# A change to a kernel

A Trainium2 kernel in raw Bass. Each change is traced through the code before it is run; then its result is given, and at the end why.

## The inputs

From the reference program:

~~~python
kernel_name = 'mk_seq_postln_d1_jaxref_r4_9fa705'
~~~

The reference program's inputs, by name, type and shape:

~~~text
L0_attn_x: float32 [8, 1024, 256]
L0_attn_w_qkv: float32 [768, 256]
L0_attn_b_qkv: float32 [768]
L0_attn_w_lepe: float32 [256, 1, 3]
L0_attn_b_lepe: float32 [256]
L0_ffn_k0: bool [512, 1024]
L0_ffn_k1: bool [1024, 1024]
L0_ffn_k2: bool [1024, 256]
L0_ffn_s0: float32 []
L0_ffn_s1: float32 []
L0_ffn_s2: float32 []
~~~

## The kernel

This version passes the check below. Parts that the changes do not touch are left out, as marked.

~~~python
from contextlib import ExitStack
import numpy as np
import concourse.bass as bass
from concourse import mybir
ALU = mybir.AluOpType
ACT = mybir.ActivationFunctionType
AXIS_XY = mybir.AxisListType.XY
F32 = mybir.dt.float32
BF16 = mybir.dt.bfloat16
F16 = mybir.dt.float16
U8 = mybir.dt.uint8
P = 128
NB, N, C = 8, 1024, 256
H, D = 16, 16
F = 1024
T = N // P
KC = C // P
KF = F // P
PAIRS = H // 2
RING = 4
LEAD = 3
PARTS = 3
STACK = 6 * D
Q_PART = (0, 0, 0, 1, 1, 2)
K_PART = (0, 1, 2, 0, 1, 0)
EPS = 1e-5
H_SCALE = 2.0 ** 11
Y0_SCALE = 2.0 ** 6
# ... lines 29 to 34 stand in the diff
LOAD = 16 * 9
PROJ = ("qA", "qB", "kA", "kB")
def b_units(kind):
    ffn, proj = kind not in ("start", "first"), kind not in ("last", "end")
    l0 = lambda th: [("L0", th, u) for u in range(4)]
    l1 = lambda th: [("L1", th, u) for u in range(4)]
    order = [("hT", 0), ("hT", 1), ("proj", 0), ("proj", 1), *l0(0), *l1(0), ("proj", 2), ("proj", 3),
             *l0(1), ("L2", 0), *l1(1), ("V", 0), ("V", 1), ("L2", 1)]
    return [u for u in order if (proj if u[0] in ("proj", "V") else ffn)]
def has_scores(kind, j, kt):
    return kind != "last" or (j + 1) * T + kt + LEAD < PAIRS * T
def has_max_rows(kind, j):
    return kind != "last" or j < PAIRS - 1
def o_rows_pair(kind, j, kt):
    if kt == 2 and j != PAIRS // 2 and not (j == 0 and kind == "first"):
# ... lines 50 to 56 stand in the diff
            n = 2 if u[0] == "S" else 1
            ring = double if n == 2 else single
            yield u, ring[used[n] % len(ring)]
            used[n] += 1
    def stage_b(extra=()):
        n = 0
        for i, u in enumerate(b_units(kind)):
            yield u, ((0, 1), (2, 3), (4, 5))[n % 3]
            n += 1
            if i == 1:
# ... lines 67 to 73 stand in the diff
    for first in (0, PAIRS // 2):
        order = []
        for j in range(first, first + PAIRS // 2):
            for kt in range(T):
                for h in range(2):
                    if has_scores(kind, j, kt):
                        order.append(("S", j, kt, h))
                    order += [("T", j, kt, h, half) for half in range(2)]
                if o_rows_pair(kind, j, kt) is not None:
                    order.append(("O rows", j - 1))
                if kt == 5 and has_max_rows(kind, j):
# ... lines 85 to 91 stand in the diff
           "O rows": ("dve", "dve"), "max rows": ("dve", "dve")}
class Units:
    BANKS = 7
    def __init__(self, psum, full, free):
        self.psum, self.full, self.free = psum, full, free
        self.bank, self.nth, self.before, self.total = {}, {}, {}, {}
        left = {}
        for kind, previous in (("start", None), ("first", "start"), ("mid", "first"), ("last", "mid"),
                               ("end", "last")):
            count = dict.fromkeys([("full", "act"), ("full", "dve"), ("free", "act"), ("free", "dve")], 0)
            user = dict(left.get(previous, {}))
            waited = {"act": -NB * N, "dve": -NB * N}
            for u, banks in plan_units(kind):
                first, last = READERS[u[0]]
# ... lines 106 to 109 left out
                count["full", first] += 1
                count["free", last] += 1
# ... lines 112 to 130 left out
    def half(self, kind, unit, i):
# ... lines 132 to 139 left out
    def wait_free(self, eng, kind, b, unit, source=None):
# ... lines 141 to 154 left out
def wait(eng, sem, value):
    if isinstance(value, int) and value <= 0:
        return
    eng.wait_ge(sem, value)
def wait_apart(eng, sem, value, long_over):
# ... lines 160 to 162 left out
    eng.wait_ge(sem, value)
# ... lines 164 to 168 left out
def build(nc, x, xT, wT, b_qk, b_v, w_lepe, b_lepe, cos, sin, k0, k1, k2, s0, s1, s2, out):
    with ExitStack() as ctx:
        def sb(name, shape, dt):
            return ctx.enter_context(nc.sbuf_tensor(name, shape, dt))
        def sem(name):
            return ctx.enter_context(nc.semaphore(name))
        q_scratch = nc.dram_tensor("q_scratch", [NB, PARTS, 2, P, N], BF16)
        k_scratch = nc.dram_tensor("k_scratch", [NB, PARTS, 2, P, N], BF16)
        q_stack = sb("q_stack", [P, RING, 2 * N], BF16)
        k_stack = sb("k_stack", [P, RING, 2 * N], BF16)
# ... lines 179 to 182 left out
        attn = sb("attn", [P, T, C], F32)
        hres = sb("hres", [P, T, C], F32)
        probs = sb("probs", [P, 4, N], F32)
        wT_sb = sb("wT_sb", [P, KC, 3 * C], F32)
        w0 = sb("w0", [P, KC, F], F16)
        w1 = sb("w1", [P, KF, F], F16)
        w2 = sb("w2", [P, KF, C], F16)
        rope = sb("rope", [P, 2, N], F32)
        cos_sb, sin_sb = rope[:, 0], rope[:, 1]
        work = sb("work", [P, 4, N], F32)
        parts = sb("parts", [P, PARTS, N], BF16)
        hT = sb("hT", [P, 2, KC, N], F16)
        h0T = sb("h0T", [P, 2, KF, N // 2], F16)
        h1T = sb("h1T", [P, 2, KF, N // 2], F16)
        o_sb = sb("o_sb", [P, 512], F32)
        lepe_rows = sb("lepe_rows", [P, 5, C], F32)
        ident = sb("ident", [P, P], F32)
        ident16 = sb("ident16", [P, P], BF16)
        bias_qk = sb("bias_qk", [P, 4], F32)
# ... lines 202 to 210 left out
        ln_consts = sb("ln_consts", [P, T, 4], F32)
        rstd = sb("rstd", [P, T], F32)
        shift = sb("shift", [P, T], F32)
        s_in = sb("s_in", [P, 3], F32)
# ... lines 215 to 222 stand in the diff
        unit_banks = ctx.enter_context(nc.psum_tensor("unit_banks", [P, Units.BANKS, 512], F32))
# ... lines 224 to 230 stand in the diff
        stack_loaded = [sem(f"stack_loaded{i}") for i in range(RING)]
        max_loaded = sem("max_loaded")
        edges_loaded = sem("edges_loaded")
        scratch_written = sem("scratch_written")
        out_stored = sem("out_stored")
        pool_setup = sem("pool_setup")
        dve_setup = sem("dve_setup")
        weights_ready = sem("weights_ready")
        max_split = sem("max_split")
        pv_done = sem("pv_done")
        o_copied = sem("o_copied")
        v_copied = sem("v_copied")
        reciprocal_done = sem("reciprocal_done")
        attn_written = sem("attn_written")
        sum_ready = sem("sum_ready")
        lepe_done = sem("lepe_done")
        elu_done = sem("elu_done")
        split_done = sem("split_done")
        ln_stats = sem("ln_stats")
        ln_scale = sem("ln_scale")
        ln_done = sem("ln_done")
        hi_ready = sem("hi_ready")
        units = Units(unit_banks, unit_full, unit_free)
# ... lines 254 to 259 stand in the diff
                r = j % RING
                cols = slice(j * 2 * N, (j + 1) * 2 * N)
                for blk, part in enumerate(Q_PART):
                    sp.dma_start(q_stack[blk * D:(blk + 1) * D, r], q_rows[b, part * D:(part + 1) * D, cols])\
                      .then_inc(stack_loaded[r], 16)
                for blk, n in ((0, 3), (3, 2), (5, 1)):
                    sp.dma_start(k_stack[blk * D:(blk + n) * D, r], k_rows[b, 0:n * D, cols])\
                      .then_inc(stack_loaded[r], 16)
            def load_max(kind, b, j):
                units.wait_read(sp, kind, b, ("max rows", j))
                for p in range(PARTS):
                    sp.dma_start(q_stack[STACK + p:STACK + p + 1, (j + 1) % RING].rearrange("o (r q) -> o r q", q=P),
                                 max_rows[p * 2 * T:(p + 1) * 2 * T, :]).then_inc(max_loaded, 16)
            def load_edges(kind, b):
                units.wait_read(sp, kind, b, ("V", 1))
                sp.dma_start(v_ext[1:P, 0, :], v_ext[0:P - 1, T, :]).then_inc(edges_loaded, 16)
                sp.dma_start(v_ext[0:P - 1, T + 1, :], v_ext[1:P, 1, :]).then_inc(edges_loaded, 16)
# ... lines 277 to 291 stand in the diff
            sp.dma_start(k1_u8, k1.rearrange("(k p) n -> p k n", p=P)).then_inc(k_loaded, 16)
# ... lines 293 to 303 stand in the diff
                        load_edges(kind, b)
                        if kind == "first":
                            units.wait_full(sp, kind, b, ("V", 1))
                            sp.dma_start(xT_sb[:], xT[2]).then_inc(xT_loaded, 16)
                        else:
                            units.wait_full(sp, kind, b, ("V", 1))
                            sp.dma_start(xT_sb[:], xT[b + 2]).then_inc(xT_loaded, 16)
                    if kind != "last" or j < PAIRS - 1:
                        load_max(kind, b, j)
                    if j == 6 and kind != "first":
                        store_out(b - 1)
                    if kind == "last" and j + RING >= PAIRS:
                        continue
                    units.wait_full(sp, kind, b, ("T", j, T - 1, 1, 1))
# ... lines 318 to 324 stand in the diff
            sp.wait_ge(out_stored, 16 * (NB + 1))
        @block.tensor
        def _(pe):
            def scores(kind, b, unit, j, t, h):
                r = j % RING
                units.wait_free(pe, kind, b, unit)
                for half in range(2):
                    last = nc.tensor.matmul(units.half(kind, unit, half),
                                            q_stack[0:STACK, r, h * N + t * P:h * N + (t + 1) * P],
                                            k_stack[0:STACK, r, h * N + half * 512:h * N + (half + 1) * 512],
                                            start=True, stop=True)
                last.then_inc(units.full_sem(unit), 1)
            def scores_T(kind, b, j, kt, h):
                r, rows = j % RING, STACK + PARTS
                for half in range(2):
                    unit = ("T", j, kt, h, half)
                    units.wait_free(pe, kind, b, unit)
                    nc.tensor.matmul(units.half(kind, unit, 0),
                                     k_stack[0:rows, r, h * N + kt * P:h * N + (kt + 1) * P],
                                     q_stack[0:rows, r, h * N + half * 512:h * N + (half + 1) * 512],
                                     start=True, stop=True).then_inc(units.full_sem(unit), 1)
            def weighted_v(kind, b, j, kt, part):
# ... lines 347 to 354 left out
                for parity in range(2):
                    for h in range(2):
# ... lines 357 to 359 left out
                        last = nc.tensor.matmul(o[:, 2 * part:2 * part + 2, :], v_pair[:, j % RING, kt, h, :],
# ... lines 361 to 363 left out
                if part == 1:
                    last.then_inc(pv_done, 1)
            def max_rows_T(kind, b, j):
                unit = ("max rows", j)
                wait(pe, max_split, b * (PAIRS * MAX_OPS) + (j + 2) * MAX_OPS)
                units.wait_free(pe, kind, b, unit)
                nc.tensor.transpose(units.half(kind, unit, 0).bitcast(BF16)[:, 0:P], max_parts[:], ident16[:])\
                  .then_inc(units.full_sem(unit), 1)
            def o_rows(kind, b, j):
# ... lines 373 to 375 left out
                for blk in range(4):
                    last = nc.tensor.transpose(units.half(kind, unit, 0)[:, blk * P:(blk + 1) * P],
                                               o_sb[:, blk * P:(blk + 1) * P], ident[:])
                last.then_inc(units.full_sem(unit), 1)
            def project(kind, b, ct):
                unit = ("proj", ct)
                units.wait_free(pe, kind, b, unit)
                for half in range(2):
                    for kc in range(KC):
                        last = nc.tensor.matmul(units.half(kind, unit, half),
# ... lines 386 to 388 left out
                last.then_inc(units.full_sem(unit), 1)
            def project_v(kind, b, half):
                unit = ("V", half)
                units.wait_free(pe, kind, b, unit)
                for t in range(4):
                    for kc in range(KC):
                        col = (4 * half + t) * P
                        last = nc.tensor.matmul(units.half(kind, unit, t // 2)[:, t % 2 * C:(t % 2 + 1) * C], xT_sb[:, kc, col:col + P],
                                                wT_sb[:, kc, 2 * C:3 * C], start=kc == 0, stop=kc == KC - 1)
                last.then_inc(units.full_sem(unit), 1)
            def transpose_h(kind, b, kc):
                unit = ("hT", kc)
                units.wait_free(pe, kind, b, unit)
                for t in range(T):
                    last = nc.tensor.transpose(units.half(kind, unit, t // 4)[:, t % 4 * P:(t % 4 + 1) * P], hres[:, t, kc * P:(kc + 1) * P], ident[:])
                last.then_inc(units.full_sem(unit), 1)
            def hidden(kind, b, layer, th, u):
                unit = (layer, th, u)
                tiles = KC if layer == "L0" else KF
                for k in range(tiles):
# ... lines 409 to 413 left out
                    for i in range(2):
                        m = (2 * u + i) * P
                        for part in range(2):
# ... lines 417 to 420 left out
                            last = nc.tensor.matmul(units.half(kind, unit, i), w, a,
                                                    start=k == 0 and part == 0,
                                                    stop=k == tiles - 1 and part == 1)
                last.then_inc(units.full_sem(unit), 1)
            def ffn_out(kind, b, th):
                unit = ("L2", th)
                units.wait_free(pe, kind, b, unit, ("L1", th, 3))
                for t in range(4):
                    for k in range(KF):
                        for part in range(2):
                            last = nc.tensor.matmul(units.half(kind, unit, t // 2)[:, t % 2 * C:(t % 2 + 1) * C],
# ... lines 432 to 434 left out
                last.then_inc(units.full_sem(unit), 1)
            def stage_b(kind, b, after_unit):
                for n, unit in enumerate(b_units(kind)):
                    if unit == ("hT", 0):
                        pe.wait_ge(ln_done, b * (2 * T) - T)
                    if unit == ("proj", 0):
                        pe.wait_ge(xT_loaded, b * 16 + 32 if kind != "start" else 16)
                    if unit[0] == "proj":
                        project(kind, b, unit[1])
                    elif unit[0] == "V":
                        project_v(kind, b, unit[1])
                    elif unit[0] == "hT":
                        transpose_h(kind, b, unit[1])
                    elif unit[0] == "L2":
                        ffn_out(kind, b, unit[1])
                    else:
                        hidden(kind, b, *unit)
                    if n in after_unit:
# ... lines 453 to 470 stand in the diff
                        stage_b(kind, b, {0: lambda: [weighted_v(kind, b, j - 1, T - 1, part) for part in range(2)],
                                          1: lambda: o_rows(kind, b, j - 1)})
                    for kt in range(T):
                        ahead = j * T + kt + T + LEAD
                        if kt == 0:
                            pe.wait_ge(max_loaded, b * (PAIRS * 48) + (j + 1) * 48)
                        if ahead % T == 0 and has_scores(kind, j, kt):
                            n = ahead // T
                            pe.wait_ge(stack_loaded[n % RING], stack_uses(b, n))
                        for h in range(2):
                            if has_scores(kind, j, kt):
                                scores(kind, b, ("S", j, kt, h), ahead // T, ahead % T, h)
# ... lines 483 to 485 left out
                            elif j != PAIRS // 2 and not (j == 0 and kind == "first"):
# ... lines 487 to 497 left out
        def _(act):
# ... lines 499 to 515 left out
            def copy_v(b, j):
                if not (isinstance(b, int) and b == 0 and j < RING):
                    act.wait_ge(pv_done, b * (PAIRS * T) + (j - RING + 1) * T)
                nc.scalar.activation(v_pair[:, j % RING, :, :, 0:D],
                                     v_ext[:, 1:T + 1, 2 * D * j:2 * D * (j + 1)]
                                     .rearrange("p t (h d) -> p t h d", d=D), ACT.Copy).then_inc(v_copied, 1)
            def tail(kind, b, j):
                copy_o(kind, b, j)
                n = j + RING
                if n < PAIRS:
                    copy_v(b, n)
                elif kind != "last":
                    if j == RING:
                        units.wait_read(act, kind, b, ("V", 1))
                    copy_v(b + 1, n - PAIRS)
# ... lines 531 to 544 stand in the diff
                units.wait_full(act, kind, b, unit)
                s = units.both(kind, unit)
                if unit[0] == "hT":
                    ins = nc.scalar.activation(hT[:, 0, unit[1], :].rearrange("p (a n) -> p a n", a=2), s,
                                               ACT.Copy, scale=H_SCALE)
                else:
                    u = unit[2]
                    dst = h0T if unit[0] == "L0" else h1T
                    ins = nc.scalar.activation(dst[:, 0, 2 * u:2 * u + 2, :], s, ACT.Relu)
                ins.then_inc(hi_ready, 1)
            def stage_b(kind, b, after_unit):
                for n, unit in enumerate(b_units(kind)):
                    if unit[0] == "proj":
                        elu_inputs(kind, b, unit[1])
                    elif unit[0] in ("hT", "L0", "L1"):
                        high_part(kind, b, unit)
                    if n in after_unit:
                        after_unit[n]()
            def normalise(m2, which, t):
                if t == 0:
# ... lines 565 to 571 stand in the diff
            for j in range(RING):
                copy_v(0, j)
            def iteration(kind, b):
                for j in range(PAIRS):
                    if j == PAIRS // 2:
                        stage_b(kind, b, {0: lambda: tail(kind, b, j - 1)})
                    for kt in range(T):
                        for h in range(2):
                            exp_probs(kind, b, j, kt, h)
                        if kt == 0 and j == 0 and kind != "first":
# ... lines 582 to 591 stand in the diff
                    copy_v(b, RING - 1)
            over_batches(act, iteration)
            tail_of_previous("end", NB)
            for t in range(T):
                normalise(2 * NB - 2, 0, t)
            stage_b("end", NB, {})
            for t in range(T):
                normalise(2 * NB - 2, 1, t)
        @block.vector
        def _(dve):
            def row_max(kind, b, unit, parity, t, h):
                units.wait_full(dve, kind, b, unit)
                nc.vector.reduce_max(maxima[:, parity, h * T + t:h * T + t + 1], units.both(kind, unit), AXIS_XY)\
                  .then_inc(units.free_sem(unit), 1)
            def split_max(kind, b, j, last_unit):
                units.wait_read(dve, kind, b, last_unit)
                n = b * (PAIRS * MAX_OPS) + (j + 1) * MAX_OPS
                m = maxima[:, (j + 1) % 2]
                part = [max_parts[:, i * 2 * T:(i + 1) * 2 * T] for i in range(PARTS)]
                nc.vector.tensor_scalar(part[0], m, -1.0, None, ALU.mult).then_inc(max_split, 1)
                dve.wait_ge(max_split, n + 1)
                nc.vector.scalar_tensor_tensor(max_rest[:], m, -1.0, part[0], ALU.mult, ALU.subtract)\
                  .then_inc(max_split, 1)
                dve.wait_ge(max_split, n + 2)
                nc.vector.tensor_copy(part[1], max_rest[:]).then_inc(max_split, 1)
                dve.wait_ge(max_split, n + 3)
                nc.vector.tensor_tensor(part[2], max_rest[:], part[1], ALU.subtract).then_inc(max_split, 1)
            def copy_max_rows(kind, b, j):
                unit = ("max rows", j)
                units.wait_full(dve, kind, b, unit)
                wait(dve, max_loaded, b * (PAIRS * 48) + (j + 1) * 48)
                nc.vector.tensor_copy(max_rows[:], units.half(kind, unit, 0).bitcast(BF16)[:, 0:P])\
                  .then_inc(units.free_sem(unit), 1)
            def normalise_o(kind, b, j, pair):
                unit = ("O rows", j)
                units.wait_full(dve, kind, b, unit)
                o = units.half(kind, unit, 0).rearrange("p (g c) -> p g c", c=32)
# ... lines 629 to 632 left out
                nc.vector.tensor_tensor(attn[:, :, 2 * D * pair:2 * D * (pair + 1)]
                                        .rearrange("p t (h d) -> p t h d", d=D),
                                        o[:, :, 0:D].rearrange("p (t h) d -> p t h d", h=2),
                                        rden[:].rearrange("p (t h) -> p t h", h=2).unsqueeze(3)
                                        .to_broadcast([P, T, 2, D]), ALU.mult)\
# ... lines 638 to 645 stand in the diff
                s = units.both(kind, unit)
                if unit[0] == "hT":
                    hi, lo = (hT[:, i, unit[1], :].rearrange("p (a n) -> p a n", a=2) for i in range(2))
                    ins = nc.vector.scalar_tensor_tensor(lo, s, H_SCALE, hi, ALU.mult, ALU.subtract)
                else:
                    u = unit[2]
                    dst = h0T if unit[0] == "L0" else h1T
                    ins = nc.vector.scalar_tensor_tensor(dst[:, 1, 2 * u:2 * u + 2, :],
                                                         s, 0.0, dst[:, 0, 2 * u:2 * u + 2, :], ALU.max, ALU.subtract)
                ins.then_inc(units.free_sem(unit), 1)
            def v_out(kind, b, half):
                unit = ("V", half)
                units.wait_full(dve, kind, b, unit)
                if half == 0 and kind != "start":
                    dve.wait_ge(v_copied, b * PAIRS + PAIRS)
                    dve.wait_ge(lepe_done, b * LEPE_OPS + LEPE_OPS)
                nc.vector.tensor_tensor(v_ext[:, 1 + 4 * half:5 + 4 * half, :].rearrange("p (a t) c -> p a t c", a=2),
                                        units.both(kind, unit).rearrange("p a (t c) -> p a t c", c=C),
                                        lepe_rows[:, 4:5].unsqueeze(1).to_broadcast([P, 2, 2, C]), ALU.add)\
                  .then_inc(units.free_sem(unit), 1)
            def ffn_residual(kind, b, th):
# ... lines 667 to 669 left out
                nc.vector.scalar_tensor_tensor(h, units.both(kind, unit).rearrange("p a (t c) -> p a t c", c=C),
                                               out_scale, h, ALU.mult, ALU.add).then_inc(units.free_sem(unit), 1)
            def stage_b(kind, b, after_unit):
                n = 0
                for i, unit in enumerate(b_units(kind)):
                    if unit[0] == "V":
                        v_out(kind, b, unit[1])
                    elif unit[0] == "L2":
                        ffn_residual(kind, b, unit[1])
                    elif unit[0] == "proj":
                        elu(kind, b, unit)
                    else:
                        low_part(kind, b, unit, n)
                        n += 1
                    if i in after_unit:
                        after_unit[i]()
            def ln_tile(m2, which, t):
                nc.vector.bn_stats(stats[:, t, :], hres[:, t, :]).then_inc(ln_stats, 1)
                if t == T - 1:
                    for i in range(T):
# ... lines 690 to 699 stand in the diff
                steps[0] += 1
                ins.then_inc(weights_ready, 1)
                dve.wait_ge(weights_ready, steps[0])
            then(nc.vector.tensor_scalar(s_sign[:], s_in[:], 0.0, 2.0, ALU.is_ge, ALU.mult))
            then(nc.vector.tensor_scalar(s_sign[:], s_sign[:], -1.0, None, ALU.add))
            then(nc.vector.tensor_scalar(s_work[:, 0:1], s_sign[:, 0:1], 2.0 * Y0_SCALE / H_SCALE, None, ALU.mult))
            then(nc.vector.tensor_scalar(s_work[:, 1:2], s_sign[:, 1:2], 2.0 * Y1_SCALE / Y0_SCALE, None, ALU.mult))
            then(nc.vector.tensor_scalar(s_work[:, 2:3], s_work[:, 1:2], -0.5, None, ALU.mult))
            then(nc.vector.tensor_tensor(s_work[:, 3:4], s_in[:, 0:1], s_sign[:, 0:1], ALU.mult))
            then(nc.vector.tensor_tensor(s_work[:, 4:5], s_in[:, 1:2], s_sign[:, 1:2], ALU.mult))
# ... lines 710 to 727 stand in the diff
                        stage_b(kind, b, {1: lambda: normalise_o(kind, b, j - 1, j - 1)})
                    for kt in range(T):
                        ahead = j * T + kt + T + LEAD
                        if kt == 5 and has_max_rows(kind, j):
                            split_max(kind, b, j, ("S", j, 4, 1))
                        if kt == 6 and has_max_rows(kind, j):
                            copy_max_rows(kind, b, j)
                        if has_scores(kind, j, kt):
                            for h in range(2):
                                row_max(kind, b, ("S", j, kt, h), (ahead // T) % 2, ahead % T, h)
                        if kt == 2 and j == 0 and kind != "first":
# ... lines 739 to 744 stand in the diff
                            ln_tile(b * 2 - 2, 0, kt)
                        if j == 4 and kind != "first":
                            if kt == 0:
# ... lines 748 to 754 left out
            stage_b("end", NB, {})
            units.wait_read(dve, "end", NB, ("L2", 1))
            for t in range(T):
                ln_tile(2 * NB - 2, 1, t)
        @block.gpsimd
# ... lines 760 to 768 stand in the diff
                    n[0] += 1
                    ins.then_inc(split_done, 1)
                    if before_dma:
# ... lines 772 to 792 stand in the diff
                n = [0]
                tmp = work[:, 0:2].rearrange("p a (t c) -> p (a t) c", c=C)
                row = lambda i: lepe_rows[:, i].unsqueeze(1).to_broadcast([P, T, C])
                def step(ins):
                    n[0] += 1
                    ins.then_inc(lepe_done, 1)
                    pool.wait_ge(lepe_done, b * LEPE_OPS + n[0])
                pool.wait_ge(x_loaded, b * 16 + 16)
                pool.wait_ge(edges_loaded, b * 32 + 32)
                for k, tap in ((1, 1), (0, 0), (2, 2)):
                    step(combine(tmp, v_ext[:, k:k + T, :], row(tap), ALU.mult))
                    step(combine(base[:], base[:], tmp, ALU.add))
                step(combine(base[:], base[:], row(3), ALU.add))
            def add_attention(b_next):
                units.wait_read(pool, *b_next, ("O rows", -1))
                b = b_next[1]
                pool.wait_ge(out_stored, b * 16)
                combine(hres[:], attn[:], base[:], ALU.add).then_inc(sum_ready, 1)
            def ln_scales(m2, which):
                g = m2 + which
                pool.wait_ge(ln_stats, g * LN_OPS + LN_OPS)
                nc.gpsimd.tensor_tensor(neg_mean[:], moments[:, :, 0], ln_consts[:, :, 1], ALU.mult)
                nc.gpsimd.tensor_tensor(var_eps[:], moments[:, :, 1], ln_consts[:, :, 2], ALU.add)\
# ... lines 816 to 819 left out
                nc.gpsimd.tensor_tensor(shift[:], neg_mean[:], rstd[:], ALU.mult).then_inc(ln_scale, 1)
            pool.dma_start(base[:], x[0]).then_inc(x_loaded, 16)
            nc.gpsimd.memset(neg_mean[:], 0.0).then_inc(out_stored, 16)
            nc.gpsimd.memset(v_pair[:], 0.0).then_inc(pool_setup, 1)
            nc.gpsimd.memset(ident[:], 0.0).then_inc(pool_setup, 1)
            for i, c in enumerate((-0.5, -1.0, EPS, 1.0)):
                nc.gpsimd.memset(ln_consts[:, :, i], c)
            nc.gpsimd.memset(v_ext[:, 0, :], 0.0)
            nc.gpsimd.memset(v_ext[:, T + 1, :], 0.0)
            pool.wait_ge(pool_setup, 2)
# ... lines 830 to 838 stand in the diff
                    wait_apart(pool, sum_ready, b, (pool_setup, 4))
                    pool.dma_start(base[:], x[b]).then_inc(x_loaded, 16)
                lepe(b)
                if kind != "first":
                    ln_scales(b * 2 - 2, 0)
                if kind != "last":
                    rotate_and_split(kind, b, b + 1, 0)
                    rotate_and_split(kind, b, b + 1, 1)
                if kind != "first":
# ... lines 848 to 852 left out
def kernel(**inputs):
# ... lines 854 to 858 left out
    order = np.concatenate([which * C + c + 2 * np.arange(D // 2)[:, None] + D * np.arange(H)[None, :]
                            for which in range(2) for c in range(2)]).reshape(-1)
    rows = np.concatenate([order, 2 * C + np.arange(C)])
# ... lines 862 to 892 left out
~~~

## The check

Each version is built for the chip and then run in the instruction-level simulator with its race detector on. The run must end, and the outputs must be finite and agree with the reference within bounds. A version can fail by a data race, a semaphore race, a deadlock, NaN or inf, wrong values, a read of memory that it has not written, or a refusal by the build. The simulator fills memory that was never written with NaN and refuses most reads of bytes that still belong to an earlier tile.

## Change 1, to the kernel above

~~~diff
--- before.py
+++ after.py
@@ -29,6 +29,7 @@
 Y1_SCALE = 2.0 ** -4
 HI_PER_BATCH = 2 + 4 * T // 2
 SPLIT_OPS = 14
+START_OPS = (10, 14, 18, 22)
 LEPE_OPS = 7
 MAX_OPS = 4
 LN_OPS = 2 * T
@@ -50,7 +51,7 @@
         return j - 1
     return None
 def plan_units(kind):
-    def attention(units, first):
+    def attention(units):
         double, single = [(0, 1), (2, 3)], [(4,), (5,), (6,)]
         used = {2: 0, 1: 0}
         for u in units:
@@ -67,7 +68,8 @@
                 yield from ((x, (6,)) for x in extra)
     if kind == "start":
         scores = [("S", -1, v, h) for v in range(T + LEAD) for h in range(2)]
-        return [*stage_b(), *attention(scores + [("max rows", -1)], 0)]
+        scores.insert(2 * (T + 1), ("max rows", -1))
+        return [*stage_b(), *attention(scores)]
     if kind == "end":
         return [(("O rows", -1), (6,)), *stage_b()]
     units = []
@@ -85,7 +87,7 @@
                     order.append(("max rows", j))
         if first:
             units += stage_b([("O rows", first - 1)])
-        units += attention(order, first)
+        units += attention(order)
     return units
 READERS = {"S": ("dve", "dve"), "T": ("act", "act"), "proj": ("act", "act"), "hT": ("act", "dve"),
            "L0": ("act", "dve"), "L1": ("act", "dve"), "L2": ("dve", "dve"), "V": ("dve", "dve"),
@@ -215,8 +217,13 @@
         s_sign = sb("s_sign", [P, 3], F32)
         s_work = sb("s_work", [P, 6], F32)
         out_scale = s_work[:, 5:6]
-        stage0 = h0T[:].rearrange("p a k n -> p (a k n)").bitcast(U8)
-        stage1 = h1T[:].rearrange("p a k n -> p (a k n)").bitcast(U8)
+        stage0 = hres[:].rearrange("p t c -> p (t c)").bitcast(U8)
+        stage1 = attn[:].rearrange("p t c -> p (t c)").bitcast(U8)
+        work_k = h1T[:].rearrange("p a k n -> p (a k n)").bitcast(F32).rearrange("p (a n) -> p a n", n=N)
+        parts_b = hT[:].rearrange("p a k n -> p (a k n)").bitcast(BF16)[:, 0:PARTS * N]\
+            .rearrange("p (a n) -> p a n", n=N)
+        def work_of(kind, which):
+            return work_k if which == 1 and kind in ("start", "first") else work[:]
         k0_u8 = stage0[:, 0:2 * KC * F].rearrange("p (k n) -> p k n", n=F)
         k2_u8 = stage0[:, 2 * KC * F:2 * KC * F + KF * C].rearrange("p (k n) -> p k n", n=C)
         k1_u8 = stage1[:, 0:KF * F].rearrange("p (k n) -> p k n", n=F)
@@ -224,7 +231,11 @@
         o_bank = ctx.enter_context(nc.psum_tensor("o_bank", [P, 512], F32))
         unit_full = {e: sem(f"unit_full_for_{e}") for e in ("act", "dve")}
         unit_free = {e: sem(f"unit_read_by_{e}") for e in ("act", "dve")}
-        weights_loaded = sem("weights_loaded")
+        proj_loaded = sem("proj_loaded")
+        rows_loaded = sem("rows_loaded")
+        start_rotated = sem("start_rotated")
+        start_split = sem("start_split")
+        start_written = sem("start_written")
         k_loaded = sem("k_loaded")
         xT_loaded = sem("xT_loaded")
         x_loaded = sem("x_loaded")
@@ -254,6 +265,13 @@
         block = ctx.enter_context(nc.Block())
         q_rows = q_scratch.ap().rearrange("b t c (i h) n -> b (t c i) (h n)", h=H)
         k_rows = k_scratch.ap().rearrange("b t c (i h) n -> b (t c i) (h n)", h=H)
+        def rotate(combine, w, step):
+            step(combine(w[:, 1], w[:, 2], sin_sb, ALU.mult))
+            step(combine(w[:, 3], w[:, 0], cos_sb, ALU.mult))
+            step(combine(w[:, 3], w[:, 3], w[:, 1], ALU.subtract))
+            step(combine(w[:, 1], w[:, 0], sin_sb, ALU.mult))
+            step(combine(w[:, 2], w[:, 2], cos_sb, ALU.mult))
+            step(combine(w[:, 1], w[:, 1], w[:, 2], ALU.add))
         @block.sync
         def _(sp):
             def load_stacks(b, j):
@@ -277,15 +295,16 @@
             def store_out(m):
                 sp.wait_ge(ln_done, (m * 2 + 2) * T)
                 sp.dma_start(out[m], hres[:]).then_inc(out_stored, 16)
+            sp.dma_start(wT_sb[:, :, 0:2 * P], wT[:, :, 0:2 * P]).then_inc(proj_loaded, 16)
             sp.dma_start(xT_sb[:], xT[0]).then_inc(xT_loaded, 16)
-            sp.dma_start(wT_sb[:], wT).then_inc(weights_loaded, 16)
-            sp.dma_start(bias_qk[:], b_qk).then_inc(weights_loaded, 16)
-            sp.dma_start(rope[:, 0], cos).then_inc(weights_loaded, 16)
-            sp.dma_start(rope[:, 1], sin).then_inc(weights_loaded, 16)
+            sp.dma_start(bias_qk[:], b_qk).then_inc(proj_loaded, 16)
+            sp.dma_start(wT_sb[:, :, 2 * P:], wT[:, :, 2 * P:]).then_inc(proj_loaded, 16)
+            sp.dma_start(rope[:, 0], cos).then_inc(rows_loaded, 16)
+            sp.dma_start(rope[:, 1], sin).then_inc(rows_loaded, 16)
             for i in range(3):
-                sp.dma_start(lepe_rows[:, i], w_lepe[i].partition_broadcast(P)).then_inc(weights_loaded, 16)
-            sp.dma_start(lepe_rows[:, 3], b_lepe.partition_broadcast(P)).then_inc(weights_loaded, 16)
-            sp.dma_start(lepe_rows[:, 4], b_v.partition_broadcast(P)).then_inc(weights_loaded, 16)
+                sp.dma_start(lepe_rows[:, i], w_lepe[i].partition_broadcast(P)).then_inc(rows_loaded, 16)
+            sp.dma_start(lepe_rows[:, 3], b_lepe.partition_broadcast(P)).then_inc(rows_loaded, 16)
+            sp.dma_start(lepe_rows[:, 4], b_v.partition_broadcast(P)).then_inc(rows_loaded, 16)
             for i, s in enumerate((s0, s1, s2)):
                 sp.dma_start(s_in[:, i:i + 1], s.partition_broadcast(P)).then_inc(k_loaded, 16)
             sp.dma_start(k0_u8, k0.rearrange("(k p) n -> p k n", p=P)).then_inc(k_loaded, 16)
@@ -293,11 +312,17 @@
             sp.dma_start(k2_u8, k2.rearrange("(k p) n -> p k n", p=P)).then_inc(k_loaded, 16)
             units.wait_full(sp, "start", 0, ("V", 1))
             sp.dma_start(xT_sb[:], xT[1]).then_inc(xT_loaded, 16)
+            for i in range(4):
+                sp.wait_ge(start_split, START_OPS[i])
+                sp.dma_start((q_scratch, k_scratch)[i // 2].ap()[0, :, i % 2].rearrange("t p n -> p t n"),
+                             (parts[:], parts_b)[i % 2]).then_inc(start_written, 16)
+            sp.wait_ge(start_written, 4 * 16)
+            load_stacks(0, 0)
+            load_stacks(0, 1)
             load_edges("start", 0)
-            sp.wait_ge(scratch_written, 4 * 16)
-            for j in range(RING):
-                load_stacks(0, j)
             load_max("start", 0, -1)
+            load_stacks(0, 2)
+            load_stacks(0, 3)
             def iteration(kind, b):
                 for j in range(PAIRS):
                     if j == PAIRS // 2 and kind != "last":
@@ -318,7 +343,7 @@
                     if j + RING < PAIRS:
                         load_stacks(b, j + RING)
                     else:
-                        sp.wait_ge(scratch_written, b * 64 + 128)
+                        sp.wait_ge(scratch_written, b * 64 + 64)
                         load_stacks(b + 1, j + RING - PAIRS)
             over_batches(sp, iteration)
             store_out(NB - 1)
@@ -453,18 +478,18 @@
                         after_unit[n]()
             def stack_uses(b, j):
                 return (b * (PAIRS // RING) + (j // RING + 1)) * LOAD
-            pe.wait_ge(weights_loaded, 9 * 16)
-            pe.wait_ge(pool_setup, 4)
+            pe.wait_ge(proj_loaded, 3 * 16)
             stage_b("start", 0, {})
             for v in range(T + LEAD):
                 j = v // T
                 if v % T == 0:
                     pe.wait_ge(stack_loaded[j], stack_uses(0, j))
-                if v == 0:
+                if v == T + 1:
                     pe.wait_ge(dve_setup, 2)
+                    max_rows_T("start", 0, -1)
                 for h in range(2):
                     scores("start", 0, ("S", -1, v, h), j, v % T, h)
-            max_rows_T("start", 0, -1)
+            pe.wait_ge(pool_setup, 5)
             def iteration(kind, b):
                 for j in range(PAIRS):
                     if j == PAIRS // 2:
@@ -531,14 +556,14 @@
             def elu_inputs(kind, b, ct):
                 unit = ("proj", ct)
                 units.wait_full(act, kind, b, unit)
-                if ct % 2 == 0:
-                    if kind != "start":
-                        act.wait_ge(lepe_done, b * LEPE_OPS + LEPE_OPS)
-                        act.wait_ge(split_done, b * (2 * SPLIT_OPS) + (2 + ct // 2) * SPLIT_OPS)
-                    elif ct:
-                        act.wait_ge(split_done, SPLIT_OPS)
+                if ct == 0 and kind != "start":
+                    act.wait_ge(lepe_done, b * LEPE_OPS + LEPE_OPS)
+                if ct % 2 == 0 and kind == "first":
+                    act.wait_ge(start_split, START_OPS[-1])
+                elif ct % 2 == 0 and kind == "mid":
+                    act.wait_ge(split_done, b * (2 * SPLIT_OPS) + ct // 2 * SPLIT_OPS)
                 for i, f in ((0, ACT.Exp), (1, ACT.Relu)):
-                    last = nc.scalar.activation(work[:, 2 * (ct % 2) + i].rearrange("p (a n) -> p a n", a=2),
+                    last = nc.scalar.activation(work_of(kind, ct // 2)[:, 2 * (ct % 2) + i].rearrange("p (a n) -> p a n", a=2),
                                                 units.both(kind, unit), f, bias=bias_qk[:, ct:ct + 1])
                 last.then_inc(units.free_sem(unit), 1)
             def high_part(kind, b, unit):
@@ -565,7 +590,7 @@
                     act.wait_ge(ln_scale, (m2 + which + 1) * 3)
                 nc.scalar.activation(hres[:, t, :], hres[:, t, :], ACT.Identity, bias=shift[:, t:t + 1],
                                      scale=rstd[:, t:t + 1]).then_inc(ln_done, 1)
-            act.wait_ge(weights_loaded, 9 * 16)
+            act.wait_ge(proj_loaded, 3 * 16)
             stage_b("start", 0, {})
             act.wait_ge(pool_setup, 4)
             units.wait_read(act, "start", 0, ("V", 1))
@@ -582,10 +607,9 @@
                             tail_of_previous(kind, b)
                         elif kt == 0 and j not in (0, PAIRS // 2):
                             tail(kind, b, j - 1)
-                        if j == 2 and kind != "first":
-                            normalise(b * 2 - 2, 0, kt)
-                        if j == 5 and kind != "first":
-                            normalise(b * 2 - 2, 1, kt)
+                        for which, start in ((0, 2 * T + 2), (1, 5 * T + 2)):
+                            if kind != "first" and 0 <= j * T + kt - start < T:
+                                normalise(b * 2 - 2, which, j * T + kt - start)
             def tail_of_previous(kind, b):
                 copy_o(kind, b, -1)
                 if kind != "end":
@@ -638,8 +662,8 @@
                   .then_inc(units.free_sem(unit), 1)
             def elu(kind, b, unit):
                 units.wait_read(dve, kind, b, unit)
-                c = 2 * (unit[1] % 2)
-                nc.vector.scalar_tensor_tensor(work[:, c], work[:, c], 1.0, work[:, c + 1], ALU.min, ALU.add)\
+                w, c = work_of(kind, unit[1] // 2), 2 * (unit[1] % 2)
+                nc.vector.scalar_tensor_tensor(w[:, c], w[:, c], 1.0, w[:, c + 1], ALU.min, ALU.add)\
                   .then_inc(elu_done, 1)
             def low_part(kind, b, unit, n):
                 dve.wait_ge(hi_ready, b * HI_PER_BATCH + (n + 1 - HI_PER_BATCH))
@@ -690,10 +714,46 @@
                         if i == 0:
                             wait_apart(dve, ln_stats, (m2 + which) * LN_OPS + T, (dve_setup, 2))
                         nc.vector.bn_aggr(moments[:, i, :], stats[:, i, :]).then_inc(ln_stats, 1)
-            nc.vector.memset(k_stack[STACK:P, :, :], 1.0)
+            def split_start(which, src, tmp, dst, i):
+                n = START_OPS[i] - 4
+                if i >= 2:
+                    dve.wait_ge(start_written, (i - 1) * 16)
+                nc.vector.tensor_copy(dst[:, 0], src).then_inc(start_split, 1)
+                dve.wait_ge(start_split, n + 1)
+                nc.vector.tensor_tensor(tmp, src, dst[:, 0], ALU.subtract).then_inc(start_split, 1)
+                dve.wait_ge(start_split, n + 2)
+                nc.vector.tensor_copy(dst[:, 1], tmp).then_inc(start_split, 1)
+                dve.wait_ge(start_split, n + 3)
+                nc.vector.tensor_tensor(dst[:, 2], tmp, dst[:, 1], ALU.subtract).then_inc(start_split, 1)
+                dve.wait_ge(start_split, n + 4)
+            for ct in range(4):
+                elu("start", 0, ("proj", ct))
+            dve.wait_ge(rows_loaded, 7 * 16)
+            dve.wait_ge(elu_done, 2)
+            n = [0]
+            def rotated(ins):
+                n[0] += 1
+                ins.then_inc(start_split, 1)
+                dve.wait_ge(start_split, n[0])
+            rotate(nc.vector.tensor_tensor, work[:], rotated)
+            split_start(0, work[:, 3], work[:, 0], parts[:], 0)
+            split_start(0, work[:, 1], work[:, 2], parts_b, 1)
+            dve.wait_ge(start_rotated, 6)
+            split_start(1, work_k[:, 3], work_k[:, 0], parts[:], 2)
+            split_start(1, work_k[:, 1], work_k[:, 2], parts_b, 3)
+            for half in range(2):
+                v_out("start", 0, half)
             dve.wait_ge(pool_setup, 4)
             nc.vector.tensor_copy(ident16[:], ident[:]).then_inc(dve_setup, 1)
             nc.vector.memset(max_parts[:], 0.0).then_inc(dve_setup, 1)
+            dve.wait_ge(dve_setup, 2)
+            for v in range(T + LEAD):
+                if v == T + 2:
+                    copy_max_rows("start", 0, -1)
+                for h in range(2):
+                    row_max("start", 0, ("S", -1, v, h), v // T, v % T, h)
+                if v == T - 1:
+                    split_max("start", 0, -1, ("S", -1, v, 1))
             dve.wait_ge(k_loaded, 6 * 16)
             steps = [0]
             def then(ins):
@@ -710,18 +770,16 @@
             then(nc.vector.tensor_tensor(s_work[:, 3:4], s_work[:, 3:4], s_work[:, 4:5], ALU.mult))
             then(nc.vector.scalar_tensor_tensor(out_scale, s_work[:, 3:4], 4.0 / Y1_SCALE, s_in[:, 2:3],
                                                 ALU.mult, ALU.mult))
-            then(nc.vector.tensor_tensor(w0[:], k0_u8[:, 0:KC], k0_u8[:, KC:2 * KC], ALU.subtract))
-            then(nc.vector.tensor_scalar(w0[:], w0[:], s_work[:, 0:1], None, ALU.mult))
-            then(nc.vector.tensor_scalar(w1[:], k1_u8, s_work[:, 1:2], s_work[:, 2:3], ALU.mult, ALU.add))
-            then(nc.vector.tensor_scalar(w2[:], k2_u8, 2.0, -1.0, ALU.mult, ALU.add))
-            dve.wait_ge(weights_loaded, 9 * 16)
-            stage_b("start", 0, {})
-            for v in range(T + LEAD):
-                for h in range(2):
-                    row_max("start", 0, ("S", -1, v, h), v // T, v % T, h)
-                if v == T - 1:
-                    split_max("start", 0, -1, ("S", -1, v, 1))
-            copy_max_rows("start", 0, -1)
+            def weights(i):
+                if i == 0:
+                    then(nc.vector.tensor_tensor(w0[:], k0_u8[:, 0:KC], k0_u8[:, KC:2 * KC], ALU.subtract))
+                    then(nc.vector.tensor_scalar(w0[:], w0[:], s_work[:, 0:1], None, ALU.mult))
+                elif i <= 4:
+                    k = slice(2 * i - 2, 2 * i)
+                    then(nc.vector.tensor_scalar(w1[:, k], k1_u8[:, k], s_work[:, 1:2], s_work[:, 2:3],
+                                                 ALU.mult, ALU.add))
+                else:
+                    then(nc.vector.tensor_scalar(w2[:], k2_u8, 2.0, -1.0, ALU.mult, ALU.add))
             def iteration(kind, b):
                 for j in range(PAIRS):
                     if j == PAIRS // 2:
@@ -739,6 +797,8 @@
                             normalise_o(kind, b, -1, PAIRS - 1)
                         elif kt == 2 and j not in (0, PAIRS // 2):
                             normalise_o(kind, b, j - 1, j - 1)
+                        if kind == "first" and j == 0 and kt < 6:
+                            weights(kt)
                         if j == 1 and kind != "first":
                             if kt == 0:
                                 dve.wait_ge(sum_ready, b)
@@ -760,9 +820,9 @@
         def _(pool):
             combine = nc.gpsimd.tensor_tensor
             def rotate_and_split(kind, b, batch, which):
-                g = (batch * 2 + which) * SPLIT_OPS
+                g = ((batch - 1) * 2 + which) * SPLIT_OPS
                 pool.wait_ge(elu_done, batch * 4 + 2 * which + 2)
-                A, B_, Cc, D_ = (work[:, i] for i in range(4))
+                w = work_of(kind, which)
                 one = ln_consts[:, 0, 3:4].to_broadcast([P, N])
                 n = [0]
                 def step(ins, before_dma=False):
@@ -772,21 +832,16 @@
                         wait_apart(pool, split_done, g + n[0], (pool_setup, 4))
                     else:
                         pool.wait_ge(split_done, g + n[0])
-                step(combine(B_, Cc, sin_sb, ALU.mult))
-                step(combine(D_, A, cos_sb, ALU.mult))
-                step(combine(D_, D_, B_, ALU.subtract))
-                step(combine(B_, A, sin_sb, ALU.mult))
-                step(combine(Cc, Cc, cos_sb, ALU.mult))
-                step(combine(B_, B_, Cc, ALU.add))
+                rotate(combine, w, step)
                 scratch = (q_scratch, k_scratch)[which]
-                for c, o in enumerate((D_, B_)):
-                    sent = ((batch * 2 + which) * 2 + c) * 16
+                for c, (o, rest) in enumerate(((w[:, 3], w[:, 0]), (w[:, 1], w[:, 0]))):
+                    sent = (((batch - 1) * 2 + which) * 2 + c) * 16
                     if not (isinstance(sent, int) and sent == 0):
                         pool.wait_ge(scratch_written, sent)
                     step(combine(parts[:, 0], o, one, ALU.mult))
-                    step(combine(A, o, parts[:, 0], ALU.subtract))
-                    step(combine(parts[:, 1], A, one, ALU.mult))
-                    step(combine(parts[:, 2], A, parts[:, 1], ALU.subtract), before_dma=True)
+                    step(combine(rest, o, parts[:, 0], ALU.subtract))
+                    step(combine(parts[:, 1], rest, one, ALU.mult))
+                    step(combine(parts[:, 2], rest, parts[:, 1], ALU.subtract), before_dma=True)
                     pool.dma_start(scratch.ap()[batch, :, c].rearrange("t p n -> p t n"), parts[:])\
                         .then_inc(scratch_written, 16)
             def lepe(b):
@@ -830,9 +885,17 @@
             nc.gpsimd.memset(v_pair[:, :, :, :, D:D + 1], 1.0).then_inc(pool_setup, 1)
             nc.gpsimd.affine_select(out=ident[:], in_=ident[:], compare_op=ALU.not_equal, fill=1.0, base=0,
                                     pattern=[[-1, P]], channel_multiplier=1).then_inc(pool_setup, 1)
-            pool.wait_ge(weights_loaded, 9 * 16)
-            rotate_and_split("start", 0, 0, 0)
-            rotate_and_split("start", 0, 0, 1)
+            pool.wait_ge(pool_setup, 4)
+            nc.gpsimd.memset(k_stack[STACK:P, :, :], 1.0).then_inc(pool_setup, 1)
+            pool.wait_ge(pool_setup, 5)
+            pool.wait_ge(rows_loaded, 7 * 16)
+            pool.wait_ge(elu_done, 4)
+            n = [0]
+            def rotated(ins):
+                n[0] += 1
+                ins.then_inc(start_rotated, 1)
+                pool.wait_ge(start_rotated, n[0])
+            rotate(combine, work_k, rotated)
             def iteration(kind, b):
                 if kind != "first":
                     add_attention((kind, b))
~~~

### Trace

1. Hunks in order.
   - `START_OPS` is added. `plan_units("start")` inserts `("max rows", -1)` at index `2*(T+1)` = 18. `attention` loses an unused argument.
   - The u8 staging moves to `hres` and `attn`. `work_k` aliases `h1T`, and `parts_b` aliases `hT`.
   - `weights_loaded` becomes `proj_loaded` and `rows_loaded`. `start_rotated`, `start_split` and `start_written` are new.
   - `rotate` becomes shared. SP issues the four start scratch DMAs and reorders the stack, edge and max loads. The `scratch_written` target falls to `b*64+64`.
   - PE: new waits, and `max_rows_T` moves to `v == T + 1`.
   - ACT: `elu_inputs` waits and buffers change, and `normalise` shifts by two kt.
   - DVE: `elu` picks its buffer, `split_start` and a new start sequence appear, `copy_max_rows` moves to `v == T + 2`, and the weights move into the first iteration.
   - Pool: rebased counts, the `k_stack` memset, and the k rotation.

2. Sizes. `hres` holds 8*256*4 = 8192 B per partition, and stage0 needs 4096 + 2048 = 6144. `attn` holds 8192, and stage1 needs 8*1024 = 8192. `h1T` is 2*8*512*2 = 16384 B, exactly four fp32 rows of 1024. `hT` is 8192 B and `parts_b` takes 6144. Every alias fits, and no new SBUF tensor is added.

3. Are the load counts complete? `proj_loaded` receives wT low, bias and wT rest: 48, matching `3 * 16`. `rows_loaded` receives cos, sin, three taps and two biases: 7*16. PE also waits `xT_loaded` 16 before proj 0. The `proj_loaded` and `rows_loaded` waits ask for full totals, so no partial mixture can meet them.

4. `start_split` by hand. `rotated` gives 6. The splits have n = 6, 10, 14, 18 and end at 10, 14, 18, 22, which are the entries of `START_OPS`. For split 0 the source is `work[:, 3]` and the temporary is `work[:, 0]`. For split 1 they are `work[:, 1]` and `work[:, 2]`, and both temporaries are dead after the rotation. The k half waits `start_rotated` 6, and Pool rotates only after `elu_done` 4.

5. `start_written`: can the wait for 16 be met by a mixture? SP issues DMA 0 at `start_split` 10 and DMA 1 at 14. DVE reaches `dve.wait_ge(start_written, (i - 1) * 16)` with i = 2 only after 14, so both DMAs may be in flight. The Trainium skill's DMA page says completion is not FIFO per issuing engine and that two in-flight DMAs sharing one semaphore can fill each other's count. The wait for 32 at i = 3 has the same shape with DMA 2. This stays an open hazard on the overwrite of `parts`. It appears only when DMA 0 is slow, since the DVE op chain and Pool's rotation lie between.

6. Is `work` free in time? `lepe(0)` writes `work[:, 0:2]` after `edges_loaded` 32. SP issues those loads after `start_written` 64, so after `start_split` 22. ACT in "first" waits `lepe_done` 7 and `start_split` 22. In "mid" with b = 1, ct 0 waits 28 (both halves of batch 1) and ct 2 waits 42 (the q half of batch 2). Pool's bases with `batch - 1` give 0, 14, 28 and agree. `scratch_written` at b = 0 needs 64, the four DMAs of batch 1.

7. Weights. `weights(0..5)` run at j = 0 of "first". `attn` is first written by `normalise_o` at j = 1, on the same engine, after waits on `weights_ready`. `hres` is first written by `add_attention` in "mid". The six calls cover w0, w1 in four pairs of k, and w2. That order holds.

8. `k_stack[96:128]` is now written by Pool with increment 5. The start scores read rows 0 to 95, and PE waits `pool_setup` 5 before any `scores_T`. `load_stacks` writes rows 0 to 95. The v_ext edge memsets precede Pool's rotation, on which `v_out` and then the edge DMAs depend through `start_rotated`.

9. The start order of max rows. The scores list has entry 2v + h, so index 18 places max rows after S(8,1) and before S(9,0). PE agrees: `if v == T + 1` runs `max_rows_T` before the scores of v = 9. Its `max_split` target is (-1+2)*4 = 4, delivered by `split_max` at v = 7, so PE does not hang.

10. DVE's order. `if v == T + 2: copy_max_rows` places the copy before v = 10, hence after `row_max` of S(9,0) and S(9,1). Do the plan's free counts still name the right reader? Both kinds have readers ("dve", "dve") and increment the same `unit_read_by_dve`. In plan order: V gives 2, S(0..8) adds 18 for 20, max rows is 21, S(9,0) is 22 and S(9,1) is 23. In DVE's order S(9,0) makes 21, S(9,1) makes 22, and the max rows copy makes 23. The iteration code does keep the orders aligned: its plan puts max rows after kt 5, and DVE copies at kt 6 before `row_max`.

11. Who relies on these values? PE's S(10,0) needs S(9,0) free at 22, which arrives after S(9,1), so it is safe. S(10,1) needs 23, which the copy supplies without needing S(10), so there is no deadlock. SP is different: `load_max` does `units.wait_read(sp, kind, b, ("max rows", j))` and then DMAs out of `max_rows`. The body of `wait_read` is left out, but `count["free", last] += 1` follows plan order, so its target is 21.

12. Value 21 is reached when `row_max` of S(9,0) ends. `copy_max_rows`, the first writer of `max_rows`, comes one `row_max` later. Does SP arrive late for another reason? Before `load_max` it runs `load_edges`, whose V reads end before the scores. Stacks 2 and 3 are issued only after `load_max`. Nothing on SP before `load_max` waits for the copy. The three DMAs into `q_stack` rows 96 to 98 therefore read `max_rows` unordered with DVE's write. Depending on DMA latency they take unwritten bytes or new ones.

13. Weighing. The unordered `max_rows` read exists on every schedule, because the count is off by position. The `start_written` mixture needs overlapping DMAs and would be reported as a semaphore race if same-queue DMAs are treated as unordered. The uninitialised read is the other face of the `max_rows` fault. The forecast is a data race between the DVE copy and SP's `load_max("start", 0, -1)`, with a semaphore race on `start_written` second.

Verdict before the run: it fails with a data race (chance of passing: 12 in 100).

### Result

The version failed with a semaphore race.

~~~text
SemaphoreRace: DVE (I-10738) waits for semaphore $108 start_written >= 16, which can be met by SP (I-72) (incremented it to 16) and also by SP (I-74) (incremented it to 32): on hardware the wait may pass after either.
~~~

## Why change 1 failed

Another version passed the same check. Against the failing version:

~~~diff
--- before.py
+++ after.py
@@ -235,7 +235,7 @@
         rows_loaded = sem("rows_loaded")
         start_rotated = sem("start_rotated")
         start_split = sem("start_split")
-        start_written = sem("start_written")
+        start_written = [sem(f"start_written_{i}") for i in range(2)]
         k_loaded = sem("k_loaded")
         xT_loaded = sem("xT_loaded")
         x_loaded = sem("x_loaded")
@@ -315,8 +315,9 @@
             for i in range(4):
                 sp.wait_ge(start_split, START_OPS[i])
                 sp.dma_start((q_scratch, k_scratch)[i // 2].ap()[0, :, i % 2].rearrange("t p n -> p t n"),
-                             (parts[:], parts_b)[i % 2]).then_inc(start_written, 16)
-            sp.wait_ge(start_written, 4 * 16)
+                             (parts[:], parts_b)[i % 2]).then_inc(start_written[i % 2], 16)
+            for i in range(2):
+                sp.wait_ge(start_written[i], 2 * 16)
             load_stacks(0, 0)
             load_stacks(0, 1)
             load_edges("start", 0)
@@ -717,7 +718,7 @@
             def split_start(which, src, tmp, dst, i):
                 n = START_OPS[i] - 4
                 if i >= 2:
-                    dve.wait_ge(start_written, (i - 1) * 16)
+                    dve.wait_ge(start_written[i % 2], 16)
                 nc.vector.tensor_copy(dst[:, 0], src).then_inc(start_split, 1)
                 dve.wait_ge(start_split, n + 1)
                 nc.vector.tensor_tensor(tmp, src, dst[:, 0], ALU.subtract).then_inc(start_split, 1)
@@ -748,7 +749,7 @@
             nc.vector.memset(max_parts[:], 0.0).then_inc(dve_setup, 1)
             dve.wait_ge(dve_setup, 2)
             for v in range(T + LEAD):
-                if v == T + 2:
+                if v == T + 1:
                     copy_max_rows("start", 0, -1)
                 for h in range(2):
                     row_max("start", 0, ("S", -1, v, h), v // T, v % T, h)
~~~

The message names the pair. SP's start loop sends all four scratch stores with `.then_inc(start_written, 16)`, and DVE at i = 2 runs `dve.wait_ge(start_written, (i - 1) * 16)`, a wait for 16. Store 0 is issued after `start_split` 10 and store 1 after 14. DVE reaches the wait only after 14, so nothing keeps store 1 from being in flight with store 0. The wait is there because `split_start(1, ..., parts[:], 2)` overwrites `parts`, the source of store 0 alone. At i = 3 the wait for 32 has the same shape: stores 0 and 2 both read `parts`, store 1 reads `parts_b`.

The deciding rule is in the message and on the DMA page of the Trainium skill: completion is not FIFO per issuing engine, and two DMAs in flight on one semaphore can fill each other's count.

The repair gives each source buffer its own semaphore, `start_written[i % 2]`. Store 2 is issued only after `start_split` 18, which DVE reaches after its wait on store 0, so 16 has one meaning. The final waits ask for `2 * 16` on each. This cures the ordering. A chip could be harmed: increments from store 1 could release DVE while a share of store 0 still reads `parts`, sending k parts to `q_scratch`. That needs store 0 to lag through at least the four operations of split 1, and was not run.

The trace in hindsight. Step 5 found the fault but left it "an open hazard" that "appears only when DMA 0 is slow". Step 13 then ranked it second, assuming timing decides. The check rejects a wait that can also be met by an increment it did not count, when that increment is ordered neither after the wait nor after the increments it counted, whatever the latency, and DVE meets this wait before any score or max-rows work.

Step 3's conclusion about full totals holds for the `proj_loaded` and `rows_loaded` waits. Steps 10 to 12 named a second fault: the plan puts max rows before S(9,0), PE issues it at `v == T + 1`, yet DVE copies at `v == T + 2`. The passing version changes this to `T + 1`, so it no longer has the disagreement. By the counts 21 and 23 the fault looks real, though `wait_read` is left out and no run shown reached it. Step 13's "uninitialised read" of `max_rows` is likewise not run.

Step 13's "exists on every schedule" was no ground for ranking it first, since the other fault is just as independent of schedule and earlier on DVE.

To carry over. When DMAs from two source buffers increment one semaphore and a wait for a partial total guards the reuse of one buffer, check whether the later DMA can be issued before that wait is met. If it can, and nothing orders its increment after those the wait counts, it is a semaphore race at any latency.
